# A change to a kernel

A Trainium2 kernel in raw Bass. Each change is traced through the code before it is run; then its result is given, and at the end why.

## The inputs

From the reference program:

~~~python
kernel_name = 'mk_flamingo_gated_d1_seqx_r4_e6a9f2'
~~~

The reference program's inputs, by name, type and shape:

~~~text
x: float32 [4, 512, 256]
ctx_1024: float32 [4, 1024, 256]
g_xattn: float32 [1]
g_ffn: float32 [1]
L0_xattn_cos: float32 [1024, 32]
L0_xattn_sin: float32 [1024, 32]
L0_xattn_ln_lat_g: float32 [256]
L0_xattn_ln_lat_b: float32 [256]
L0_xattn_ln_ctx_g: float32 [256]
L0_xattn_ln_ctx_b: float32 [256]
L0_xattn_Wq: float32 [256, 1024]
L0_xattn_Wkv: float32 [256, 2048]
L0_xattn_Wo: float32 [1024, 256]
L0_xattn_bo: float32 [256]
L0_ffn_w1: float32 [4, 256, 1024]
L0_ffn_b1: float32 [4, 1024]
L0_ffn_w2: float32 [4, 1024, 256]
L0_ffn_b2: float32 [4, 256]
L0_ffn_wr: float32 [256, 4]
L0_ffn_br: float32 [4]
~~~

## The kernel

This version passes the check below. Parts that the changes do not touch are left out, as marked.

~~~python
from contextlib import ExitStack
import concourse.bass as bass
from concourse import mybir
ALU = mybir.AluOpType
ACT = mybir.ActivationFunctionType
F32 = mybir.dt.float32
F32R = mybir.dt.float32r
EPS = 1e-5
CLIP = 11.0
EXP_LOW, EXP_HIGH = 1.6701700790245659e-05, 59874.14171519782
def flamingo_kernel(nc, x, ctx_in, g_xattn, g_ffn, cos, sin, lat_g, lat_b, ctx_g, ctx_b, w_q, w_kv, w_o, b_o,
                    w_1, b_1, w_2, b_2, w_r, b_r, out):
    P = 128
    B, N, D = x.shape
    S = ctx_in.shape[1]
    INNER = w_q.shape[1]
    HALF = cos.shape[1]
    DH = 2 * HALF
    E, _, HID = w_1.shape
    KT = D // P
    UNITS = INNER // (4 * DH)
    UW = 4 * DH
    ST = S // P
    NT = N // P
# ... lines 25 to 28 left out
    MT = HID // P
    EARLY = (B - 1) * NT
    TS = 256
    TOKENS = B * N
    JOBS = (2 * TOKENS) // TS + E - 1
    FULL = (2 * EARLY * P) // TS - E + 1
    OPEN = FULL + E
# ... lines 36 to 41 stand in the diff
            return stack.enter_context(nc.sbuf_tensor(name, [P] + shape, dt))
        def ps(name, width):
            return stack.enter_context(nc.psum_tensor(name, [P, width], F32))
        def sem(name):
            return stack.enter_context(nc.semaphore(name))
        w2all = sb("w2all", [E * 2 * MT * D], F32R)
# ... lines 48 to 51 left out
        lat_t = acts[:, 4 * S:4 * S + 4 * N].rearrange("p (l k n) -> p l k n", l=2, k=KT)
        o_sp = acts[:, 4 * S + 4 * N:].rearrange("p (l q n) -> p l q n", l=2, q=2)
        x_k = acts[:, 4 * S:4 * S + 4 * N].rearrange("p (t l k n) -> p t l k n", t=2, l=2, k=KT)
        q_hid = sb("q_hid", [8 * N], F32R)
        q_sp = q_hid[:, 0:4 * N].rearrange("p (r l n) -> p r l n", r=2, l=2)
        hid_sp = q_hid[:, 0:4 * N].rearrange("p (r l n) -> p r l n", r=4, l=2)
# ... lines 58 to 62 left out
        pall = prob[:].rearrange("p a h n -> p (a h n)")
        wkv_raw = pall.rearrange("p (u k w n) -> p u k w n", u=4, k=KT, w=2)
        acc = sb("acc", [2, 2 * N])
        xacc = sb("xacc", [B * NT, D])
# ... lines 67 to 70 left out
        rows = sb("rows", [4, REC])
        more = sb("more", [4, REC])
# ... lines 73 to 94 left out
        sel = sb("sel", [4, 2, 2])
        target = sb("target", [4, 2], mybir.dt.int32)
        r_keep = sb("r_keep", [48])
# ... lines 98 to 131 left out
        f_neg = f_stats[:, 40:40 + 2 * NT]
        f_mv = f_stats[:, 96:128].rearrange("p (t c) -> p t c", c=2)
        f_rs = f_stats[:, 128:160].rearrange("p (a t) -> p a t", a=2)
# ... lines 135 to 140 stand in the diff
        temp = lat_r[:].rearrange("p t d -> p (t d)")
        blank = temp[:, 760:760 + REC]
        r_counts = temp[:, 0:96]
# ... lines 144 to 165 left out
        y_all = [lat_r[:], acc[:, 0, :].rearrange("p (t d) -> p t d", t=NT), more[:, :, 0:D]]
# ... lines 167 to 170 left out
        mi = ps("mi", N)
        hb = [kv[:], sc[0][:, 0:N], sc[0][:, N:2 * N], pv[:]]
        yb = [sc[1][:, 0:N], sc[1][:, N:2 * N]]
        xs_d = nc.dram_tensor("slots_x", [JOBS * TS, REC], F32)
        ys_d = nc.dram_tensor("tokens_y", [2 * TOKENS, D], F32)
# ... lines 176 to 186 left out
        const2 = sem("const2")
# ... lines 188 to 239 left out
        slots_clear = sem("slots_clear")
# ... lines 241 to 249 left out
        s_tr = sem("s_tr")
        s_high = sem("s_high")
        s_ready = sem("s_ready")
# ... lines 253 to 259 stand in the diff
        cs_out = sem("cs_out")
        y_took = sem("y_took")
        z_took = sem("z_took")
        ld_b2 = sem("ld_b2")
        ld_c = [sem("ld_c0"), sem("ld_c1")]
# ... lines 265 to 270 stand in the diff
        f_ldw = [sem("f_ldw0"), sem("f_ldw1")]
        f_stat = sem("f_stat")
        f_agg = sem("f_agg")
# ... lines 274 to 287 left out
        w_low = sem("w_low")
# ... lines 289 to 294 left out
        h_mm = sem("h_mm")
# ... lines 296 to 299 left out
        y_mm = sem("y_mm")
        fin = sem("fin")
# ... lines 302 to 310 left out
        QH = N // 2
# ... lines 312 to 315 left out
        def wait(eng, semaphore, count):
            if count > 0:
                eng.wait_ge(semaphore, count)
# ... lines 319 to 335 left out
        def piece_raw(piece):
            i = RAW_OF[piece]
            spare = more[:].rearrange("p t d -> p (t d)")[:, 0:1024]
# ... lines 339 to 341 left out
        def piece_of(piece, part):
            if piece < KT:
                return w1_of(0, piece, part)
            at = (piece - KT) * 2048 + part * 1024
            return w2all[:, at:at + 1024]
        def hidden_bank(n):
            return sc[1][:, N:2 * N] if n in (3, 7) else hb[n % 4]
        def w1_of(job, k, part):
            if job % 2 == 0:
                return acts[:, (part * KT + k) * 1024:(part * KT + k + 1) * 1024]
            if part == 0:
                return q_hid[:, 4 * N + k * 1024:4 * N + (k + 1) * 1024]
            return (wq[:].rearrange("p l k n -> p (l k n)"), acts[:, 4 * S + 4 * N:4 * S + 4 * N + 1024])[k]
        def w2_of(e, m, part):
            return w2all[:, bass.ds(e * 4096 + (m // 4 * 2 + part) * 1024 + m % 4 * D, D)]
# ... lines 357 to 368 left out
        def raw_of(job, k):
            if job == 1:
                return wraw[:, k * 1024:(k + 1) * 1024]
            at = (job % 2 * KT + k) * 1024
# ... lines 373 to 395 left out
        def _(sp):
# ... lines 397 to 407 left out
            def load_wo(b, u, last):
# ... lines 409 to 412 left out
                for g in range(4):
                    half, h = g // 2, g % 2
                    at = h * DH + half * 32
                    sp.dma_start(w_raw[g * 32:(g + 1) * 32], w_o[u * UW:(u + 1) * UW, :].rearrange("(q p) n -> p q n", p=P)
                                 [at:at + 32]).then_inc(ld_wo, 16)
# ... lines 418 to 421 left out
            def before():
# ... lines 423 to 429 left out
                sp.dma_start(xacc[:, 0:NT, :], x[0].rearrange("(a p) d -> p a d", p=P)).then_inc(ld_x[0], 16)
# ... lines 431 to 443 left out
                for t in range(1, B):
                    sp.dma_start(xacc[:, t * NT:(t + 1) * NT, :], x[t].rearrange("(a p) d -> p a d", p=P)).then_inc(ld_x[1], 16)
            def step(b, u, s, last):
# ... lines 447 to 454 left out
                    load_ctx(b + 1, i - LOAD)
                if last and i == STEPS:
# ... lines 457 to 462 stand in the diff
                if last and u == UNITS - 1:
                    for piece in LOADS_AT[s]:
                        load_piece(piece, expert[0])
# ... lines 466 to 469 left out
            expert = [None]
            def load_piece(piece, e):
# ... lines 472 to 485 left out
                else:
                    src = w_2[(piece - KT) // 2].rearrange("(h m p) n -> h p m n", h=2, p=P)[(piece - KT) % 2]
                    sp.dma_start(piece_raw(piece).rearrange("p (m n) -> p m n", n=D), src).then_inc(ld_p[i], 16)
            def load_slots(k):
# ... lines 490 to 494 left out
                wait(sp, s_tr, k - 1)
                wait(sp, chosen, k - 1)
                sp.dma_start(x_slots[:, k % 2], xs_d[k * TS:(k + 1) * TS, :].rearrange("(i p) d -> p i d", p=P)
                             ).then_inc(ld_slot[k % 2], 16)
            def load_weights(job):
# ... lines 500 to 506 left out
                else:
                    sp.wait_ge(w_low, job - 2)
                    if job - 2 in SHARED:
                        sp.wait_ge(shared_low, SHARED.index(job - 2) + 1)
                at = job % 2 * KT * 1024
# ... lines 512 to 514 left out
            def load_constant(n):
                if n == 0:
                    sp.wait_ge(p_low, PIECES)
                wait(sp, c_took, 2 * (n - 1))
# ... lines 519 to 521 left out
            def load_tokens(n):
                b, r = n // 2, n % 2
                if n == 0:
                    sp.wait_ge(cs_mm, 1)
                    sp.wait_ge(y_done[0], 32 * ((DONE + 1) // 2))
                    sp.wait_ge(y_done[1], 32 * (DONE // 2))
# ... lines 528 to 539 stand in the diff
            sp.dma_start(b2_rows, b_2[:]).then_inc(ld_b2, 16)
            load_constant(0)
            load_constant(1)
# ... lines 543 to 547 left out
                if 6 <= k < 13:
                    load_constant(2 * (k - 5))
                    load_constant(2 * (k - 5) + 1)
# ... lines 551 to 562 stand in the diff
        def _(pool):
            g = nc.gpsimd
            def ctx_scale(b, t):
# ... lines 566 to 569 left out
            def lat_scale(b):
# ... lines 571 to 574 left out
                def chain(ins):
                    n[0] = n[0] + 1
                    ins.then_inc(l_ch, 1)
                    pool.wait_ge(l_ch, n[0])
# ... lines 579 to 584 left out
                g.tensor_tensor(e1, e2, r, ALU.mult).then_inc(l_scale, 1)
            def wq_low(b, u):
                pool.wait_ge(wq_high, b * UNITS + u + 1)
                g.tensor_tensor(wq[:, 1], w_raw[:], wq[:, 0].bitcast(F32), ALU.subtract).then_inc(wq_ready, 1)
            def wo_low(b, u):
                pool.wait_ge(wo_high, b * UNITS + u + 1)
                g.tensor_tensor(wo[:, 1], w_raw[:], wo[:, 0].bitcast(F32), ALU.subtract).then_inc(wo_ready, 1)
            def rotate(b, u, t):
# ... lines 593 to 595 left out
                wait(pool, rot, n)
                g.tensor_tensor(rot_s[:].rearrange("p (h a c) -> p h a c", h=4, a=2), kh[:, :, ::-1, :],
                                sinb[:, t].unsqueeze(1).to_broadcast([P, 4, 2, HALF]), ALU.mult).then_inc(rot2, 1)
# ... lines 599 to 606 left out
            def rows_scale(lo, hi):
                pool.wait_ge(f_kept, hi // NT)
                n = hi - lo
                g.tensor_tensor(f_rs[:, 0, lo:hi], f_mv[:, lo:hi, 1], eps[:, 0:1].to_broadcast([P, n]), ALU.add).then_inc(f_eps, 1)
                pool.wait_ge(f_eps, 1 if lo == 0 else 2)
                g.tensor_tensor(f_rs[:, 1, lo:hi], f_rs[:, 0, lo:hi], mhalf[:, 0:1].to_broadcast([P, n]),
                                ALU.pow).then_inc(f_rstd, 1)
                if lo == 0:
                    pool.wait_ge(f_rstd, 1)
                    g.tensor_tensor(f_neg, f_mv[:, 0:hi, 0], f_rs[:, 1, 0:hi], ALU.mult).then_inc(neg_mean, 1)
                    pool.wait_ge(neg_mean, 1)
                    g.tensor_scalar(f_neg, f_neg, -1.0, None, ALU.mult).then_inc(neg_mean, 1)
            def scatter(n):
# ... lines 620 to 626 stand in the diff
                    pool.wait_ge(rows_out, NT)
                if n == 16:
                    pool.wait_ge(rec_out, 3)
# ... lines 630 to 633 left out
            def scatter_late(n):
                j, r = EARLY + n // 2, n % 2
                if n == 0:
                    pool.wait_ge(r_routed, 2)
                    pool.wait_ge(rec_out, 4)
                g.indirect_dma_start(xs_d[:], bass.IndirectOffsetOnAxis(ap=route[:, r, j:j + 1], axis=0),
                                     scatter_row(j), None,
# ... lines 641 to 646 stand in the diff
                                         bounds_check=2 * TOKENS - 1, oob_is_err=False).then_inc(y_done[k % 2], 16)
            def w1_low(job, chunk):
                k, cols = chunk // 2, slice(chunk % 2 * 512, (chunk % 2 + 1) * 512)
# ... lines 650 to 654 left out
                low = g.tensor_tensor(w1_of(job, k, 1)[:, cols], raw_of(job, k)[:, cols],
                                      w1_of(job, k, 0)[:, cols].bitcast(F32), ALU.subtract)
                if chunk == (2 if job in SHARED else 3):
                    low.then_inc(w_low, 1)
            def before():
# ... lines 660 to 663 left out
                g.memset(more[:], 0.0).then_inc(f_norm, NT)
# ... lines 665 to 667 left out
                g.affine_select(out=ident[:], in_=ident[:], compare_op=ALU.not_equal, fill=1.0, base=0,
                                pattern=[[-1, P]], channel_multiplier=1).then_inc(const, 1)
                g.affine_select(out=tri[:], in_=ones[:], compare_op=ALU.is_gt, fill=0.0, base=0,
                                pattern=[[1, P]], channel_multiplier=-1).then_inc(const2, 1)
                g.iota(index[:], pattern=[[1, 24]], base=0, channel_multiplier=0,
                       allow_small_or_imprecise_dtypes=True).then_inc(const2, 1)
                g.iota(spans[:], pattern=[[TS, 6]], base=TS, channel_multiplier=0,
                       allow_small_or_imprecise_dtypes=True).then_inc(const2, 1)
                g.iota(token[:], pattern=[[P, B * NT]], base=-FAR, channel_multiplier=1,
                       allow_small_or_imprecise_dtypes=True).then_inc(const2, 1)
                g.iota(below[:], pattern=[[1, E + 1], [-1, E]], base=0, channel_multiplier=0,
                       allow_small_or_imprecise_dtypes=True).then_inc(const2, 1)
                pool.wait_ge(const2, 5)
                g.tensor_scalar(below[:], below[:], 0.0, None, ALU.is_gt).then_inc(const2, 1)
# ... lines 682 to 692 left out
            def step(b, u, s, last):
# ... lines 694 to 712 left out
                if last and i == STEPS:
                    pool.wait_ge(l_tr, 2 * B)
                    g.memset(blank, 0.0).then_inc(zeroed, 1)
# ... lines 716 to 718 left out
            for job in range(1, JOBS):
                for chunk in range(3 if job in SHARED else 4):
                    w1_low(job, chunk)
                for n in range(*LATE_SCATTERS.get(job, (0, 0))):
                    scatter_late(n)
                if job == 2:
# ... lines 725 to 732 stand in the diff
            def bcast(v):
                return v.rearrange("(a n) -> a n", a=1).to_broadcast([P, v.shape[0]])
            def k_split(b, u, t):
                act.wait_ge(k_tr, kv_no(b, u, t) + 1)
                a.activation(k_part(u, t, 0), tr[:, 0:UW].rearrange("p (j s) -> p j s", j=2), ACT.Copy).then_inc(k_out, 1)
            def kv_evac(b, u, t):
                act.wait_ge(kv_ready, kv_no(b, u, t) + 1)
                wait(act, rot2, kv_no(b, u, t))
                bank = kv_bank(b, u, t)
                a.activation(k_raw[:], bank[:, 0:UW], ACT.Copy).then_inc(kraw_out, 1)
                a.activation(val[:, u % 2, t, :], bank[:, UW:2 * UW], ACT.Copy).then_inc(kv_out, 1)
            def ctx_affine(b, t, bank, high=True):
                act.wait_ge(c_tr, tile_no(b, t) + 1)
                wait(act, c_ready, tile_no(b, t))
                for dst in ((ctx_t[:, 0, :, t * P:(t + 1) * P], c_aff) if high else (c_aff,)):
                    for k in range(KT):
                        last = a.activation(dst[:, k, :], bank[:, k * P:(k + 1) * P], ACT.Identity,
                                            scale=affine[:, 2, k:k + 1], bias=affine[:, 3, k:k + 1])
                last.then_inc(c_affd, 1)
            def lat_affine(b, hf, bank):
                act.wait_ge(l_tr, b * 2 + hf + 1)
                wait(act, l_ready, b * 2 + hf)
                if hf == 0 and b:
                    act.wait_ge(f_lmm, 2 * b + 1)
                for dst in (lat_t[:, 0, :, hf * QH:(hf + 1) * QH], l_aff):
                    for k in range(KT):
                        last = a.activation(dst[:, k, :], bank[:, k * QH:(k + 1) * QH], ACT.Identity,
                                            scale=affine[:, 0, k:k + 1], bias=affine[:, 1, k:k + 1])
                last.then_inc(l_affd, 1)
            def o_round(b, p):
                act.wait_ge(o_norm, pair_no(b, p) + 1)
                a.activation(o_sp[:, 0, p % 2, :], recip[:], ACT.Copy).then_inc(o_high, 1)
# ... lines 765 to 770 left out
            def wq_round(b, u):
                act.wait_ge(ld_wq, (b * UNITS + u + 1) * 16)
                a.activation(wq[:, 0], w_raw[:], ACT.Copy).then_inc(wq_high, 1)
            def wo_round(b, u):
                act.wait_ge(ld_wo, (b * UNITS + u + 1) * 64)
                a.activation(wo[:, 0], w_raw[:], ACT.Copy).then_inc(wo_high, 1)
            def q_round(b, p):
                act.wait_ge(q_mm, pair_no(b, p) + 1)
                a.activation(q_sp[:, p % 2, 0, :], mi[:], ACT.Copy).then_inc(q_high, 1)
# ... lines 780 to 834 left out
            def step(b, u, s, last):
# ... lines 836 to 863 left out
                if last and i == R_RANK + 1:
                    act.wait_ge(f_diff, 1)
                    a.activation(f_tmp[:, 0:EARLY, :], f_logit[:, 0:EARLY, :], ACT.Exp).then_inc(f_exp, 1)
# ... lines 867 to 877 left out
            def gelu(n):
                job, m = n // MT, n % MT
                act.wait_ge(h_mm, n + 1)
                h = hidden_bank(n)[:, 0:TS]
                a.activation(h, h, ACT.Gelu, bias=b1k[:, n:n + 1]).then_inc(h_act, 1)
                if m in ACT_HIGHS:
                    act.wait_ge(h_act, n + 1)
                    wait(act, y_mm, n - 3)
                    a.activation(hid_sp[:, n % 4, 0, 0:TS], h, ACT.Identity, bias=ngbk[:, n:n + 1]).then_inc(h_higha, 1)
            def bias_gelu(lo, hi, part):
# ... lines 888 to 890 left out
                a.activation(ngbk[:, lo:hi], gbk[:, lo:hi], ACT.Copy, scale=-1.0).then_inc(ngbk_done, 1)
# ... lines 892 to 894 left out
            for n in range(JOBS * MT):
# ... lines 896 to 907 left out
                if job == LATE_RANK and m == 0:
                    x_out(B, 0, tr[:], 0)
                    x_out(B, 1, mi[:], 1)
                if job == LATE_RANK + 1 and m == 6:
                    act.wait_ge(f_diff, 2)
# ... lines 913 to 926 stand in the diff
            v = nc.vector
            def ctx_stats(b, t):
                dve.wait_ge(ld_ctx[t % 4], b * (16 * ST // 4) + 16 * (t // 4 + 1))
                v.bn_stats(c_bn[:, t % 4, :], rows[:, t % 4, 0:D]).then_inc(c_st, 1)
            def ctx_aggregate(b, t):
                v.bn_aggr(c_mv[:, t % 4, :], c_bn[:, t % 4, :]).then_inc(c_ag, 1)
            def ctx_norm(b, t):
                dve.wait_ge(c_rstd, tile_no(b, t) + 1)
                v.tensor_scalar(rows[:, t % 4, 0:D], rows[:, t % 4, 0:D], c_mv[:, t % 4, 0:1], c_rs[:, t % 4, 1:2],
                                ALU.subtract, ALU.mult).then_inc(c_norm, 1)
            def ctx_low(b, t):
                dve.wait_ge(c_affd, tile_no(b, t) + 1)
                v.tensor_tensor(ctx_t[:, 1, :, t * P:(t + 1) * P], c_aff[:], ctx_t[:, 0, :, t * P:(t + 1) * P].bitcast(F32),
                                ALU.subtract).then_inc(c_ready, 1)
            def ctx_split(t):
# ... lines 942 to 944 left out
                v.tensor_tensor(ctx_t[:, 1, :, t * P:(t + 1) * P], c_aff[:], ctx_t[:, 0, :, t * P:(t + 1) * P].bitcast(F32),
                                ALU.subtract).then_inc(c_ready, 1)
            def k_low(b, u, t):
                dve.wait_ge(k_out, kv_no(b, u, t) + 1)
                v.tensor_tensor(k_part(u, t, 1), tr[:, 0:UW].rearrange("p (j s) -> p j s", j=2),
                                k_part(u, t, 0).bitcast(F32), ALU.subtract).then_inc(k_ready, 1)
            def lat_stats(b, t):
                first = b == 0
                dve.wait_ge(ld_x[0 if first else 1], 16 if first else 16 * (B - 1))
                row = xacc[:, b * NT + t, :]
                v.bn_stats(l_bn[:, t, :], row).then_inc(l_st, 1)
            def lat_aggregate(b, t):
                v.bn_aggr(l_mv[:, t, :], l_bn[:, t, :]).then_inc(l_ag, 1)
            def lat_norm(b, t):
                dve.wait_ge(l_scale, b + 1)
                row = xacc[:, b * NT + t, :]
                v.tensor_scalar(lat_r[:, t, :], row, l_mv[:, t, 0:1], l_rs[:, 0, t:t + 1],
                                ALU.subtract, ALU.mult).then_inc(l_norm, 1)
            def lat_low(b, hf):
                dve.wait_ge(l_affd, b * 2 + hf + 1)
                sl = slice(hf * QH, (hf + 1) * QH)
                v.tensor_tensor(lat_t[:, 1, :, sl], l_aff[:], lat_t[:, 0, :, sl].bitcast(F32),
                                ALU.subtract).then_inc(l_ready, 1)
# ... lines 968 to 1019 left out
            def residual(b, u, hf, bank=mi):
                dve.wait_ge(wo_mm, (b * UNITS + u) * 2 + hf + 1)
                dst = xacc[:, b * NT + 2 * hf:b * NT + 2 * hf + 2, :]
# ... lines 1023 to 1161 left out
            def rows_bias(j, first):
                if first == 0:
                    dve.wait_ge(ld_bo, 16)
                row = row_at(xacc, j)
# ... lines 1166 to 1170 left out
            def rows_keep(b):
                dve.wait_ge(f_agg, b * NT + NT)
                dst = f_mv[:, b * NT:(b + 1) * NT, :]
# ... lines 1174 to 1186 left out
            def logits(b, hf):
                dve.wait_ge(f_lmm, 2 * b + hf + 2)
                at = b * NT + 2 * hf
# ... lines 1190 to 1196 left out
            def chain(ins):
                n_chain[0] += 1
                ins.then_inc(f_chain, 1)
                dve.wait_ge(f_chain, n_chain[0])
# ... lines 1201 to 1255 left out
            def route_slots():
# ... lines 1257 to 1264 left out
                v.tensor_copy(route[:, :, 0:EARLY], r_slot[:, :, 0:EARLY]).then_inc(r_routed, 1)
# ... lines 1266 to 1276 left out
            def tile_biases(lo, hi):
                K = hi - lo
                held = r_owner[:, lo:hi]
                v.tensor_tensor(mine[:, lo:hi, :], held.unsqueeze(2).to_broadcast([P, K, E]),
                                index[:, 0:E].unsqueeze(1).to_broadcast([P, K, E]), ALU.is_equal).then_inc(mine_out, 1)
                b1e = b1t[:].rearrange("p (e m) -> p e m", e=E)
                for e in range(E):
                    ins = v.scalar_tensor_tensor(r_bias[:, e, 0:K], held.unsqueeze(2).to_broadcast([P, K, MT]), float(e),
                                                 b1e[:, e].unsqueeze(1).to_broadcast([P, K, MT]), ALU.is_equal, ALU.mult)
                chain(ins)
                v.tensor_reduce(b1k[:, lo * MT:hi * MT].rearrange("p (k m) -> p k m", m=MT),
# ... lines 1288 to 1294 stand in the diff
                chain(v.tensor_copy(r_counts[:, 0:2 * NT * E], mi[:, 2 * P:2 * P + 2 * NT * E]))
                totals = r_counts[:, NT * E:2 * NT * E].rearrange("p (t e) -> p e t", e=E)
                chain(v.tensor_reduce(r_num, totals, mybir.AxisListType.X, ALU.add))
                chain(v.tensor_tensor(r_num, r_num, r_rem, ALU.add))
                chain(v.tensor_tensor(r_over[:, :, 0:2], r_num.unsqueeze(2).to_broadcast([P, E, 2]),
                                      spans[:, 0:2].unsqueeze(1).to_broadcast([P, E, 2]), ALU.is_gt))
                chain(v.tensor_reduce(r_tiles, r_over[:, :, 0:2], mybir.AxisListType.X, ALU.add))
                chain(v.tensor_tensor(r_prod[:, 0:E], below[:, 0:E], r_tiles.unsqueeze(1).to_broadcast([P, E, E]), ALU.mult))
# ... lines 1303 to 1308 left out
            def late_places():
                place = r_counts[:, 0:NT * E].rearrange("p (t e) -> p t e", e=E)
                at, fit = r_pos[:, 0:NT], r_fit[:, 0:NT]
# ... lines 1312 to 1318 left out
            def late_slots():
                places(r_pos[:, 0:NT], f_rank[:, EARLY:, :], NT)
                v.tensor_copy(route[:, :, EARLY:], r_slot[:, :, 0:NT]).then_inc(r_routed, 1)
# ... lines 1322 to 1328 left out
            def piece_low(piece):
                dve.wait_ge(p_high, piece + 1)
                v.tensor_tensor(piece_of(piece, 1), piece_raw(piece), piece_of(piece, 0).bitcast(F32),
                                ALU.subtract).then_inc(p_low, 1)
            def slots_low(k):
                dve.wait_ge(s_high, k + 1)
                v.tensor_tensor(x_k[:, k % 2, 1], slot_bank(k)[:].rearrange("p (k n) -> p k n", k=KT), x_k[:, k % 2, 0].bitcast(F32),
                                ALU.subtract).then_inc(s_ready, 1)
# ... lines 1337 to 1349 left out
            def constant(n):
# ... lines 1351 to 1355 left out
                for i in range(2):
                    src, c = w2_st[:, n % 2, i], gb[:, e * MT + 2 * q + i:e * MT + 2 * q + i + 1]
                    if n == i == 0:
                        v.tensor_scalar(c_part, src, c, None, ALU.mult).then_inc(c_took, 1)
                    else:
                        dve.wait_ge(c_took, 2 * n + i)
                        v.scalar_tensor_tensor(c_part, src, c, c_part, ALU.mult, ALU.add).then_inc(c_took, 1)
            def constant_sum():
                dve.wait_ge(cs_mm, 1)
                v.tensor_scalar(csum, mi[:, 0:D], fgate, None, ALU.mult).then_inc(cs_out, 1)
                dve.wait_ge(cs_out, 1)
            def finish(t):
                dst = xacc[:, t * NT:(t + 1) * NT, :]
                v.tensor_tensor(dst, dst, csum.unsqueeze(1).to_broadcast([P, NT, D]), ALU.add).then_inc(fin, 1)
            def hidden(n):
                dve.wait_ge(h_act, n + 1)
                wait(dve, y_mm, n - 3)
                m = n % MT
                src, dst, c = hidden_bank(n)[:, 0:TS], hid_sp[:, n % 4], gbk[:, n:n + 1]
                if m in ACT_HIGHS:
                    dve.wait_ge(h_higha, n // MT * len(ACT_HIGHS) + ACT_HIGHS.index(m) + 1)
                else:
                    v.tensor_scalar(dst[:, 0, 0:TS], src, c, None, ALU.subtract).then_inc(h_high, 1)
                    own = [q for q in range(MT) if q not in ACT_HIGHS]
                    dve.wait_ge(h_high, n // MT * len(own) + own.index(m) + 1)
                v.scalar_tensor_tensor(dst[:, 1, 0:TS], src, c, dst[:, 0, 0:TS].bitcast(F32),
                                       ALU.subtract, ALU.subtract).then_inc(h_ready, 1)
            def shared_part(job):
                dve.wait_ge(w_high, job * 4)
                v.tensor_tensor(w1_of(job, 1, 1)[:, 512:1024], raw_of(job, 1)[:, 512:1024],
                                w1_of(job, 1, 0)[:, 512:1024].bitcast(F32), ALU.subtract).then_inc(shared_low, 1)
            def copy_slots(k):
                dve.wait_ge(y_mm, (k + 1) * MT)
                wait(dve, y_done[k % 2], 32 * (k // 2))
                for i in range(2):
                    last = v.tensor_scalar(y_st[:, k % 2, i], yb[k % 2][:, i * D:(i + 1) * D], sel[:, k % 4, i, 0:1], None,
                                           ALU.mult)
                last.then_inc(y_copied, 1)
            def add_tokens(n):
                b = n // 2
                dve.wait_ge(ld_y[n % 3], 16 * (n // 3 + 1))
                dve.wait_ge(fin, B)
# ... lines 1398 to 1409 stand in the diff
                job, m = n // MT, n % MT
                if n == OPEN * MT:
                    dve.wait_ge(gbk_done, 2)
# ... lines 1413 to 1416 left out
                    normalise(B - 1, PAIRS - 1)
                if n == 2:
                    o_low(B - 1, PAIRS - 1)
# ... lines 1420 to 1431 stand in the diff
                        rows_stats(EARLY + t, t)
                if job == 1 and m == 0:
                    dve.wait_ge(f_stat, B * NT)
# ... lines 1435 to 1437 left out
                if job == 1 and m in (6, 7):
                    late_norm(EARLY + 2 * (m - 6))
# ... lines 1440 to 1453 left out
                if job == LATE_RANK + 2:
                    if m == 5:
                        last_gates(EARLY, B * NT)
                    if m == 6:
                        late_slots()
                        records(EARLY)
# ... lines 1460 to 1464 left out
                    constant(2 * (job - 6) + m - 5)
                if job == 14 and m == 7:
# ... lines 1467 to 1479 stand in the diff
            def three(dst, lhs, rhs, start, stop, **kw):
                mm(dst, lhs(0), rhs(0), start=start, stop=False, **kw)
                mm(dst, lhs(0), rhs(1), start=False, stop=False, **kw)
                return mm(dst, lhs(1), rhs(0), start=False, stop=stop, **kw)
            def ctx_turn(b, t, bank):
                pe.wait_ge(c_norm, tile_no(b, t) + 1)
                for k in range(KT):
                    last = nc.tensor.transpose(bank[:, k * P:(k + 1) * P], rows[:, t % 4, k * P:(k + 1) * P], ident[:])
# ... lines 1488 to 1502 left out
            def kv_make(b, u, t):
                pe.wait_ge(c_ready, tile_no(b, t) + 1)
                wait(pe, rot1, t - 1 if is_first(b, u) else kv_no(b, u, t))
# ... lines 1506 to 1510 left out
            def k_turn(b, u, t):
                pe.wait_ge(rot, kv_no(b, u, t) + 1)
                wait(pe, k_ready, kv_no(b, u, t))
# ... lines 1514 to 1516 left out
            def score(b, u, s, i):
# ... lines 1518 to 1522 left out
                wait(pe, exp_done[i], step_no(b, u, s))
# ... lines 1524 to 1529 left out
            def values(b, u, s):
# ... lines 1531 to 1535 left out
                for i in range(2):
                    pe.wait_ge(clamped[i], step_no(b, u, s) + 1)
                    for g in range(4):
                        half, h = g // 2, g % 2
                        at = (2 * j + h) * DH + half * 32
# ... lines 1541 to 1543 left out
            def denominators(b, p):
                for i in range(2):
                    pe.wait_ge(summed[i], (pair_no(b, p) + 1) * 3)
                    for g in range(4):
                        half, h = g // 2, g % 2
                        at = h * N + half * QH
# ... lines 1550 to 1552 left out
            def direct(b, u, s):
# ... lines 1554 to 1558 left out
                for i in range(2):
                    for g in range(4):
                        half, h = g // 2, g % 2
                        at = h * N + half * QH
# ... lines 1563 to 1587 left out
            def count_slots():
                pe.wait_ge(r_masked, 1)
                pe.wait_ge(const2, 3)
                at = UW + EARLY * E
# ... lines 1592 to 1597 left out
            def late_counts():
                pe.wait_ge(r_masked, 2)
                at, end = 2 * P, 2 * P + NT * E
# ... lines 1601 to 1690 left out
            def hidden(n):
                job, m = n // MT, n % MT
                if m == 0:
                    pe.wait_ge(s_ready, job + 1)
                    if job:
                        pe.wait_ge(w_low, job)
# ... lines 1697 to 1706 left out
                for k in range(KT):
                    last = three(hidden_bank(n)[:, 0:TS], lambda l: w1_of(job, k, l)[:, m * P:(m + 1) * P],
                                 lambda l: x_k[:, job % 2, l, k, :], k == 0, k == KT - 1)
                last.then_inc(h_mm, 1)
            expert = [None]
            def outputs(n):
                job, m = n // MT, n % MT
# ... lines 1714 to 1716 left out
                if m == 0:
                    wait(pe, y_copied, job - 1)
                    if job in (0, OPEN):
                        pe.wait_ge(r_owned, 1 + job // OPEN)
                    expert[0] = pe.value_load(expert_of(job), min_val=0, max_val=E - 1)
                for i in range(2):
                    last = three(yb[job % 2][:, i * D:(i + 1) * D], lambda l: hid_sp[:, n % 4, l, i * P:(i + 1) * P],
                                 lambda l: w2_of(expert[0], m, l), m == 0 and i == 0, m == MT - 1 and i == 1,
                                 skip_group_check=True)
                last.then_inc(y_mm, 1)
            def constants():
                pe.wait_ge(c_took, 2 * E * NT)
                pe.wait_ge(ld_b2, 16)
                mm(mi[:, 0:D], ones[:], c_part, start=True, stop=False)
                mm(mi[:, 0:D], ones[0:E, :], b2_rows, start=False, stop=True).then_inc(cs_mm, 1)
# ... lines 1732 to 1737 left out
            for n in range(JOBS * MT):
                job, m = n // MT, n % MT
# ... lines 1740 to 1752 left out
                if job == LATE_RANK - 1 and m == 5:
# ... lines 1754 to 1757 left out
                    x_turn(1, mi)
                if job == LATE_RANK - 1 and m == 7:
                    pe.wait_ge(f_raw, 2 * B + 2)
                    router(B, 0, mi, 0, 0)
                    router(B, 1, mi, 1, 2)
                if job == LATE_RANK and m == 5:
                    pe.wait_ge(f_lout, 2 * B + 2)
# ... lines 1765 to 1770 stand in the diff
def kernel(**inputs):
    import numpy as np
    import concourse.bacc as bacc
# ... lines 1774 to 1784 left out
~~~

## The check

Each version is built for the chip and then run in the instruction-level simulator with its race detector on. The run must end, and the outputs must be finite and agree with the reference within bounds. A version can fail by a data race, a semaphore race, a deadlock, NaN or inf, wrong values, a read of memory that it has not written, or a refusal by the build. The simulator fills memory that was never written with NaN and refuses most reads of bytes that still belong to an earlier tile.

## Change 1, to the kernel above

~~~diff
--- before.py
+++ after.py
@@ -36,6 +36,7 @@
     DONE = (2 * EARLY * P) // TS + E
     REC = D + 2 * E
     FAR = 4 * TOKENS
+    LAST = JOBS - 1
     assert (P, KT, ST, NT, STEPS, DH, N) == (128, 2, 8, 4, ST, 64, 512)
     with ExitStack() as stack:
         def sb(name, shape, dt=F32):
@@ -135,6 +136,11 @@
         c_part = recip[:, 0:D]
         csum = recip[:, D:2 * D]
         b2_rows = k_raw[0:E]
+        z_rows = pall[:, 0:2 * 4 * D].rearrange("p (r i d) -> p r i d", r=2, d=D)
+        slot_no = pall[:, 4 * N:5 * N]
+        hot = q_hid[:, 4 * N:6 * N].rearrange("p (i n) -> p i n", i=2)
+        y_sp = q_hid[:, 6 * N:8 * N].rearrange("p (i l d) -> p i l d", i=2, l=2)
+        local = r_keep[:, 28:32].rearrange("p (a i) -> p a i", a=2)
         w2_st = acc[:, 0, :].rearrange("p (b m n) -> p b m n", b=2, m=2)
         xt_raw = [l_aff[:], w_raw[:]]
         y_st = acc[:, 1, :].rearrange("p (b i n) -> p b i n", b=2, i=2)
@@ -253,7 +259,7 @@
         y_copied = sem("y_copied")
         y_done = [sem("y_done0"), sem("y_done1")]
         ld_y = [sem(f"ld_y{i}") for i in range(3)]
-        ld_z = [sem(f"ld_z{i}") for i in range(NT)]
+        ld_z = sem("ld_z")
         gbk_done = sem("gbk_done")
         ngbk_done = sem("ngbk_done")
         cs_mm = sem("cs_mm")
@@ -265,6 +271,9 @@
         c_took = sem("c_took")
         chosen = sem("chosen")
         late_scattered = sem("late_scattered")
+        hot_ready = sem("hot_ready")
+        y_high = sem("y_high")
+        y_late = sem("y_late")
         rec_out = sem("rec_out")
         g_eps = sem("g_eps")
         g_rstd = sem("g_rstd")
@@ -457,6 +466,10 @@
                     sp.wait_ge(zeroed, 1)
                     sp.dma_start(xs_d[:].rearrange("(t p) d -> p t d", p=P),
                                  blank.unsqueeze(1).to_broadcast([P, JOBS * TS // P, REC])).then_inc(slots_clear, 16)
+                    for r in range(2):
+                        at = r * TOKENS + (B - 1) * N
+                        sp.dma_start(ys_d[at:at + N, :].rearrange("(t p) d -> p t d", p=P),
+                                     blank[:, 0:D].unsqueeze(1).to_broadcast([P, NT, D])).then_inc(slots_clear, 16)
                 if last and i == 3 * STEPS - 3:
                     sp.wait_ge(r_owned, 1)
                     expert[0] = sp.value_load(owner[0:1, 0:1], min_val=0, max_val=E - 1)
@@ -528,12 +541,13 @@
                 wait(sp, y_took, n - 2)
                 at = r * TOKENS + b * N
                 sp.dma_start(y_all[n % 3], ys_d[at:at + N, :].rearrange("(i p) d -> p i d", p=P)).then_inc(ld_y[n % 3], 16)
-            def load_last(i):
-                if i == 0:
-                    sp.wait_ge(y_done[0], 32 * ((JOBS + 1) // 2))
-                    sp.wait_ge(y_done[1], 32 * (JOBS // 2))
-                at = (B - 1) * N + i * P
-                sp.dma_start(rows[:, i, 0:D], ys_d[at:at + P, :]).then_inc(ld_z[i], 16)
+            def load_last():
+                sp.wait_ge(y_done[0], 32 * (JOBS // 2))
+                sp.wait_ge(y_done[1], 32 * (JOBS // 2))
+                sp.wait_ge(w_low, JOBS - 1)
+                for r in range(2):
+                    at = r * TOKENS + (B - 1) * N
+                    sp.dma_start(z_rows[:, r], ys_d[at:at + N, :].rearrange("(i p) d -> p i d", p=P)).then_inc(ld_z, 16)
             attention(before, step)
             load_weights(2)
             sp.wait_ge(rot, B * BS)
@@ -551,12 +565,14 @@
             for n in range(2 * (B - 1)):
                 load_tokens(n)
             for b in range(B - 1):
-                sp.wait_ge(y_took, 2 * b + 2)
+                if b == B - 2:
+                    load_last()
+                    sp.wait_ge(y_late, 2)
+                else:
+                    sp.wait_ge(y_took, 2 * b + 2)
                 sp.dma_start(out[b].rearrange("(a p) d -> p a d", p=P), xacc[:, b * NT:(b + 1) * NT, :]).then_inc(stored, 16)
-            for i in range(NT):
-                load_last(i)
             for i in range(0, NT, 2):
-                sp.wait_ge(z_took, 2 * i + 2)
+                sp.wait_ge(z_took, 2 + i // 2 + 1)
                 sp.dma_start(out[B - 1][i * P:(i + 1) * P, :], xacc[:, EARLY + i, :]).then_inc(stored, 16)
             sp.wait_ge(stored, 16 * (B - 1 + NT))
         @block.gpsimd
@@ -620,7 +636,7 @@
                 j, r = (n // 2 + (2 * NT, 0, NT)[n // 8]) % EARLY, n % 2
                 if n == 0:
                     pool.wait_ge(r_routed, 1)
-                    pool.wait_ge(slots_clear, 16)
+                    pool.wait_ge(slots_clear, 48)
                     pool.wait_ge(rec_out, 1)
                 if n == 8:
                     pool.wait_ge(rec_out, 2)
@@ -641,6 +657,8 @@
                                      bounds_check=JOBS * TS - 1, oob_is_err=False).then_inc(late_scattered, 16)
             def scatter_y(k):
                 pool.wait_ge(y_copied, k + 1)
+                if k == 0:
+                    pool.wait_ge(slots_clear, 48)
                 for i in range(2):
                     g.indirect_dma_start(ys_d[:], bass.IndirectOffsetOnAxis(ap=target[:, k % 4, i:i + 1], axis=0),
                                          y_st[:, k % 2, i, :], None,
@@ -725,8 +743,16 @@
                     rows_scale(EARLY, B * NT)
                 if job > 1:
                     scatter_y(job - 2)
+            g.iota(slot_no, pattern=[[1, N]], base=0, channel_multiplier=0,
+                   allow_small_or_imprecise_dtypes=True).then_inc(const2, 1)
             scatter_y(JOBS - 2)
-            scatter_y(JOBS - 1)
+            for r in range(2):
+                n = 2 * (B - 2) + r
+                pool.wait_ge(ld_y[n % 3], 16 * (n // 3 + 1))
+                pool.wait_ge(fin, B)
+                wait(pool, y_late, r)
+                dst = xacc[:, (B - 2) * NT:(B - 1) * NT, :]
+                g.tensor_tensor(dst, dst, y_all[n % 3], ALU.add).then_inc(y_late, 1)
         @block.scalar
         def _(act):
             a = nc.scalar
@@ -913,14 +939,12 @@
                     a.activation(f_tmp[:, EARLY:, :], f_logit[:, EARLY:, :], ACT.Exp).then_inc(f_exp, 1)
                 if job == LATE_RANK + 5 and m == 6:
                     bias_gelu(OPEN * MT, JOBS * MT, 1)
-            act.wait_ge(y_done[0], 32 * ((JOBS + 1) // 2))
-            act.wait_ge(y_done[1], 32 * (JOBS // 2))
-            act.wait_ge(y_took, 2 * (B - 1))
-            for i in range(NT):
-                at = TOKENS + (B - 1) * N + i * P
-                act.dma_start(more[:, i, 0:D], ys_d[at:at + P, :]).then_inc(ld_z[i], 16)
+            act.wait_ge(y_mm, JOBS * MT)
+            for i in range(2):
+                a.activation(y_sp[:, i, 0], yb[LAST % 2][:, i * D:(i + 1) * D], ACT.Copy,
+                             scale=sel[:, LAST % 4, i, 0:1]).then_inc(y_high, 1)
             for i in range(1, NT, 2):
-                act.wait_ge(z_took, 2 * i + 2)
+                act.wait_ge(z_took, 2 + i // 2 + 1)
                 act.dma_start(out[B - 1][i * P:(i + 1) * P, :], xacc[:, EARLY + i, :]).then_inc(stored, 16)
         @block.vector
         def _(dve):
@@ -1288,7 +1312,7 @@
                                 r_bias[:, :, 0:K].rearrange("p e k m -> p k m e"),
                                 mybir.AxisListType.X, ALU.add).then_inc(r_biased, 1)
             def route_biases():
-                dve.wait_ge(slots_clear, 16)
+                dve.wait_ge(slots_clear, 48)
                 tile_biases(0, OPEN)
             def late_spill():
                 dve.wait_ge(r_count, 2)
@@ -1398,12 +1422,29 @@
                 wait(dve, y_took, n)
                 dst = xacc[:, b * NT:(b + 1) * NT, :]
                 v.tensor_tensor(dst, dst, y_all[n % 3], ALU.add).then_inc(y_took, 1)
-            def add_last(i):
-                dve.wait_ge(ld_z[i], 16 * 2)
-                row = xacc[:, EARLY + i, :]
-                for r in range(2):
-                    wait(dve, z_took, 2 * i + r)
-                    v.tensor_tensor(row, row, (rows, more)[r][:, i, 0:D], ALU.add).then_inc(z_took, 1)
+            def last_places():
+                chain(v.tensor_scalar(local[:, 0], sel[:, LAST % 4, :, 1], float(FAR - (B - 1) * N), None, ALU.add))
+                chain(v.tensor_scalar(local[:, 1], local[:, 0], float(TOKENS), -float(TOKENS), ALU.is_ge, ALU.mult))
+                chain(v.tensor_tensor(local[:, 0], local[:, 0], local[:, 1], ALU.add))
+            def one_hot(i):
+                if i == 0:
+                    dve.wait_ge(const2, 7)
+                    dve.wait_ge(h_mm, LAST * MT)
+                v.tensor_scalar(hot[:, i], slot_no, local[:, 0, i:i + 1], None, ALU.is_equal).then_inc(hot_ready, 1)
+            def split_last(i):
+                dve.wait_ge(y_high, i + 1)
+                v.scalar_tensor_tensor(y_sp[:, i, 1], yb[LAST % 2][:, i * D:(i + 1) * D], sel[:, LAST % 4, i, 0:1],
+                                       y_sp[:, i, 0].bitcast(F32), ALU.mult, ALU.subtract).then_inc(y_copied, 1)
+            def add_rows(r):
+                dve.wait_ge(ld_z, 32)
+                wait(dve, z_took, r)
+                dst = xacc[:, EARLY:, :]
+                v.tensor_tensor(dst, dst, z_rows[:, r], ALU.add).then_inc(z_took, 1)
+            def add_last(half):
+                dve.wait_ge(cs_mm, half + 2)
+                dve.wait_ge(z_took, 2)
+                dst = xacc[:, EARLY + 2 * half:EARLY + 2 * half + 2, :].rearrange("p t d -> p (t d)")
+                v.tensor_tensor(dst, dst, hb[half][:], ALU.add).then_inc(z_took, 1)
             piece_low(PIECES - 1)
             dve.wait_ge(gbk_done, 1)
             for n in range(JOBS * MT):
@@ -1420,12 +1461,14 @@
                 if n == 4:
                     residual(B - 1, UNITS - 1, 0)
                     residual(B - 1, UNITS - 1, 1, pv)
-                if m == 2 and job:
+                if job and m == (1 if job == LAST else 2):
                     copy_slots(job - 1)
                 if m == 3 and job + 1 < JOBS:
                     slots_low(job + 1)
                 if m == 4 and job + 1 < JOBS:
                     choose(job + 1)
+                    if job + 1 == LAST:
+                        last_places()
                 if job == 0 and m in (6, 7):
                     dve.wait_ge(wo_out, B * UNITS * 2)
                     for t in range(2 * m - 12, 2 * m - 10):
@@ -1467,13 +1510,19 @@
                     constant_sum()
                 if job in (15, 16) and m in (5, 7):
                     finish(2 * (job - 15) + m // 7)
-                if job == 17 and m in (5, 7):
-                    add_tokens(m // 7)
-                if job == 18 and m % 2:
-                    add_tokens(2 + m // 2)
-            copy_slots(JOBS - 1)
-            for i in range(NT):
-                add_last(i)
+                if job == LAST - 1 and m > 4:
+                    add_tokens(m - 5)
+                if job == LAST and m == 2:
+                    add_tokens(3)
+                if job == LAST and m in (4, 5):
+                    one_hot(m - 4)
+            dve.wait_ge(y_mm, JOBS * MT)
+            for i in range(2):
+                split_last(i)
+            for r in range(2):
+                add_rows(r)
+            for half in range(2):
+                add_last(half)
         @block.tensor
         def _(pe):
             mm = nc.tensor.matmul
@@ -1765,6 +1814,19 @@
                     late_counts()
                 if job == 14 and m == 4:
                     constants()
+            pe.wait_ge(hot_ready, 2)
+            for half in range(2):
+                for i in range(2):
+                    for l in range(2):
+                        if half == l == 0:
+                            pe.wait_ge(y_high, i + 1)
+                        if half == 0 and l == 1:
+                            pe.wait_ge(y_copied, JOBS - 1 + i + 1)
+                        for t in range(2):
+                            at = (2 * half + t) * P
+                            last = mm(hb[half][:, t * D:(t + 1) * D], hot[:, i, at:at + P], y_sp[:, i, l, :],
+                                      start=i == l == t == 0, stop=i == l == t == 1, skip_group_check=True)
+                last.then_inc(cs_mm, 1)
 INPUTS = ["x", "ctx_1024", "g_xattn", "g_ffn", "L0_xattn_cos", "L0_xattn_sin", "L0_xattn_ln_lat_g", "L0_xattn_ln_lat_b",
           "L0_xattn_ln_ctx_g", "L0_xattn_ln_ctx_b", "L0_xattn_Wq", "L0_xattn_Wkv", "L0_xattn_Wo", "L0_xattn_bo",
           "L0_ffn_w1", "L0_ffn_b1", "L0_ffn_w2", "L0_ffn_b2", "L0_ffn_wr", "L0_ffn_br"]
~~~

### Trace

1. The diff, in order.
- `LAST = JOBS - 1`.
- New views: `z_rows` is pall columns 0:2048 and `slot_no` is pall 2048:2560. `hot` is q_hid 2048:3072, `y_sp` is q_hid 3072:4096, and `local` is r_keep 28:32.
- `ld_z` becomes one semaphore. `hot_ready`, `y_high` and `y_late` are new.
- SP zeroes two blocks of `ys_d`, so `slots_clear` reaches 48. `load_last` now fills `z_rows`. Its stores wait on `y_late` and on new `z_took` counts.
- Pool: 48 in the waits, an iota, no `scatter_y(JOBS-1)`, and two adds into xacc.
- ACT: two rounding copies from `yb`.
- DVE: `last_places`, `one_hot`, `split_last`, `add_rows`, `add_last`, and shifted `add_tokens`/`copy_slots`.
- PE: a closing one-hot matmul group into hb[0] and hb[1], incrementing `cs_mm`.

2. Sizes. N=512, KT=2, D=256, NT=4. The old `add_tokens` calls cover n=0..5, so 2(B-1)=6 and B=4. TOKENS is 2048 and EARLY is 12. The 4096-column stride per expert in `w2_of` gives MT=8. The old calls in jobs 17 and 18 fit E=4, so JOBS=19, LAST=18, OPEN=13 and DONE=16.

3. Does the zeroing meet its users? Three DMAs give 16 each, so 48 is the full count; any smaller value would not prove landing. `scatter(0)`, `route_biases` and `scatter_y(0)` all wait for 48. Zeroed rows are 1536:2048 and 3584:4096. Each destination is [128,4,256] and the source is a broadcast of `blank[:, 0:D]`, all fp32. Closed by the three edited waits; no other `slots_clear` wait is printed.

4. Can job 18 hold early tokens, whose rows would then be lost? `load_tokens(0)` already waits only for 16 jobs: `32 * ((DONE + 1) // 2)` and `32 * (DONE // 2)` are 256 each. Early rows therefore lie in jobs 0..15, and job 18 holds batch 3 or empty slots.

5. `last_places` arithmetic. `token` starts at -FAR = -8192, and the added constant is 8192-1536 = 6656. A late token of rank 0 gives 0..511. Rank 1 gives 2048..2559, and the `is_ge 2048` correction brings it to 0..511. An empty slot with 0 gives 6656, then 4608, matching no column. How `choose` fills `sel` is left out; this reading fits `token` and the bounds check. Each step passes through `chain`, which waits on completion, so the DVE read-after-write is covered. Other users of r_keep 28:32 are not printed.

6. Is `hot`/`y_sp` still weight storage? Odd jobs use q_hid 2048:4096 for `w1_of(job, k, 0)`, the last being job 17. `one_hot(0)` waits `h_mm` ≥ 144, after every job 17 hidden matmul. PE's job 17 hidden work had itself waited for `w_low`. ACT writes `y_sp` only after `y_mm` ≥ 152. `hid_sp` ends at column 2048. These bytes are free.

7. pall. `raw_of` for job 18 starts at 0, under `z_rows`; `load_last` waits `w_low` ≥ 18, which job 18's low parts raise. If job 18 were in SHARED, DVE would read part of it too, but `y_done` 288 rests on `scatter_y(17)`, hence on `copy_slots(17)` inside job 18, later on DVE than that reading. `slot_no` covers job 17's k=0 half. Pool read that itself in `w1_low(17, ...)`, and before the iota it waits in `scatter_y(16)` for `y_copied` 17, which DVE raises after job 17's first hidden matmuls, and those waited for `w_low` 17; the shared DVE columns are in k=1. The iota writes before DVE reads through `const2`: five increments, one for `below`, and the new one make 7.

8. Token adds. DVE does n=0,1,2 at job 17 m=5,6,7 and n=3 at job 18 m=2, so `y_took` ends at 4. SP stores batches 0 and 1 at 2 and 4. `load_tokens(4)` and `(5)` need `y_took` 2 and 3. Pool waits ld_y[1] ≥ 32 for n=4 and ld_y[2] ≥ 32 for n=5, then `fin` ≥ 4, with `y_late` between the adds. All operands are SBUF. SP stores batch 2 after `y_late` 2.

9. Does the earlier `copy_slots(17)`, at n=145, stall? It needs `y_mm` 144, that is outputs up to n=143. DVE's `hidden(143)` is already issued. The PE lag is left out; even four hidden tiles ahead, n=147 would need only the bank of n=143. `y_copied` becomes 18 there, then 19 and 20 from `split_last`. PE waits `JOBS - 1 + i + 1` = 19, 20, which agree.

10. Waits around the end. `load_last` needs 32*9 = 288 on each `y_done`: jobs 0,2..16 and 1,3..17, nine each. `ld_z` reaches 32 and `add_rows` waits for 32. `z_took` is 2 after the rows, then 3 and 4; SP and ACT stores wait for 3 and 4. Stores total 3+4, matching the final wait. The new `cs_mm` values 2 and 3 come from PE after the old 1.

11. The PE group. hb[0] is kv and hb[1] is sc[0] 0:512, separate banks. Only i=l=t=0 starts; t=1's first matmul finds cleared bits and overwrites, as the Trainium skill's PSUM page states for later groups on disjoint columns. Lhs is [128,128], rhs [128,256]. PE begins after `y_high`, which follows `y_mm` 152, so every hidden reader of those banks has finished.

12. Do ACT and DVE meet on one bank? ACT's i=0 raises `y_high` to 1; `split_last(0)` may then read columns 0:256 of `yb[0]` while ACT's i=1 reads 256:512. Nothing orders those reads, and both span all quadrants. The PSUM page counts even two reads on one bank as a collision on silicon. No data hazard exists between them, since both only read and PE has finished writing. Whether the simulator's detector flags two reads is not settled by the printed text.

13. New operands. ACT reads PSUM with a [P,1] scale into SBUF; `split_last` has one PSUM input and one SBUF input in fp32 view. DVE writes F32R in `hot` as it does in `hid_sp`. The Trainium skill allows a per-partition scale on an ACTIVATE.

14. Weighing. Counts, aliases and arithmetic agree. The riskiest access is the unordered pair of reads in `yb[0]`, which would be met as a bank conflict if reads are counted. The riskiest memory reuse is `z_rows` over raw weights, closed by `sp.wait_ge(w_low, JOBS - 1)`. The forecast leans to a pass, with a bank conflict as the main alternative.

Verdict before the run: it passes the check (chance of passing: 63 in 100).

### Result

The version failed with a data race.

~~~text
PsumBankConflict: PSUM bank conflict (core 0): DVE READ(sc1) and the earlier Activation READ(sc1) both use PSUM bank 2, partitions 0-31, and nothing orders them: the earlier instruction is Activation instruction #1269 and engine DVE is only synchronized with Activation instructions through #1268.
Prior Instruction I-4893 : ACT Activation out=[dt.float32r@q_hid_set+3584:[[4096, 128], [1, 256]]] in=[dt.float32@sc1_set+256:[[1024, 128], [1, 256]], 0, dt.float32@sel_set+10:[[16, 128], [1, 1]], 0] func=ActivationFunctionType.Copy  update:S[y_high]++1
Current Instruction I-8888 : DVE TensorScalarPtr wait:S[y_high]>=1 out=[dt.float32r@q_hid_set+3328:[[4096, 128], [1, 256]]] in=[dt.float32@sc1_set:[[1024, 128], [1, 256]], dt.float32@sel_set+8:[[16, 128], [1, 1]], dt.float32@q_hid_set+3072:[[4096, 128], [1, 256]]] op0=AluOpType.mult reverse0=False op1=AluOpType.subtract reverse1=False apply_transpose=False is_tensor_scalar_addr=False is_scalar_tensor_tensor=True is_tensor_tensor_scan=False negate_second_output=False  update:S[y_copied]++1
~~~

## Trying a fix

Step 12 found this pair: Activation instruction #1269, reading `sc1_set+256`, is the `i=1` copy, while DVE I-8888 is `split_last(0)`, whose `y_high` wait of 1 covers only #1268. The count must be 2 before either DVE read of bank 2.

~~~diff
--- before.py
+++ after.py
@@ -1433,5 +1433,5 @@
                 v.tensor_scalar(hot[:, i], slot_no, local[:, 0, i:i + 1], None, ALU.is_equal).then_inc(hot_ready, 1)
             def split_last(i):
-                dve.wait_ge(y_high, i + 1)
+                dve.wait_ge(y_high, 2)
                 v.scalar_tensor_tensor(y_sp[:, i, 1], yb[LAST % 2][:, i * D:(i + 1) * D], sel[:, LAST % 4, i, 0:1],
                                        y_sp[:, i, 0].bitcast(F32), ALU.mult, ALU.subtract).then_inc(y_copied, 1)
~~~

Both ACT copies now finish before DVE's first read of the bank. ACT waits on nothing from DVE between them, and PE's `y_copied` waits of 19 and 20 still follow, so no cycle arises. The closing matmuls write other banks, and `add_last(0)` reads `kv` while PE fills `sc[0]`. The remaining risk is a second fault in code the run had not reached, such as `add_rows` or the one-hot sums. Chance of passing: 86 in 100.

The patched version passed the check.

The run confirms that counting both copies first clears the conflict; the patched version was not run on a chip. The patch cures the fault and gives up only the overlap of `split_last(0)` with ACT's second copy. "The count must be 2" is too strong: ACT could instead wait for `y_copied` 19 before that copy. `split_last(1)` already waited for 2.

## Why change 1 failed

Two engines on one PSUM bank and quadrant at once collide, reads against reads included: the message applies this rule, and the Trainium skill's PSUM page states it. That page measures wrong read data and status 1004, so a chip run in which the reads overlap is harmed (not run). In the kernel before change 1, DVE alone read the last job's `yb`, through `copy_slots(JOBS - 1)`.

The trace in hindsight. Step 12 found the exact pair, yet closed with "Whether the simulator's detector flags two reads is not settled by the printed text". The check as printed names a data race and no bank conflict, so the sentence is true of that text. But the skill page cited in the same step counts read against read as a collision, which was reason enough to forecast a failure. Its "No data hazard exists between them" is true of the bytes, but on PSUM two engines conflict by bank and quadrant.

Step 14 then demoted the finding to an alternative and rested on a pass. The line `dve.wait_ge(y_high, i + 1)`, against an ACT loop with no wait between its two copies, already showed that nothing orders `split_last(0)` against the `i=1` copy.

The patched version's pass agrees with the recounts of steps 2, 9 and 10: JOBS 19, 288 on each `y_done`, `y_copied` 19 and 20, `z_took` 3 and 4. In step 7, `slot_no` covers only the first 512 columns of the presumed k=0 raw block, not the whole.

To carry over. When a change lets two engines share a PSUM result piece by piece, check which bank and quadrant each piece lies in. Unordered accesses by two engines to one bank and quadrant are a conflict, reads of disjoint columns included.
